# A change to a kernel

A Trainium2 kernel in Tile for eight cores. Each change is traced through the code before it is run; then its result is given, and at the end why.

## The inputs

From the reference program:

~~~python
kernel_name = 'mk_adaln_ffn_d2_seqx_r4_bd91c2'
~~~

The reference program's inputs, by name, type and shape, before any split over the cores:

~~~text
x: bfloat16 [128, 64, 1024]
cond_128: bfloat16 [128, 128]
fside_S_0: bfloat16 [64]
L0_cond_W0: bfloat16 [128, 128]
L0_cond_b0: bfloat16 [128]
L0_cond_W1: bfloat16 [128, 128]
L0_cond_b1: bfloat16 [128]
L0_cond_W2: bfloat16 [128, 8]
L0_cond_b2: bfloat16 [8]
L0_cond_weight: bfloat16 [8, 64, 64, 1]
L0_cond_bias_k: bfloat16 [8, 64]
L0_ffn_W_base: bfloat16 [1024, 1024]
L0_ffn_b_base: bfloat16 [1024]
L0_ffn_W_gate: bfloat16 [8, 1024]
L0_ffn_W_thr: bfloat16 [1, 1024]
L0_ffn_b_thr: bfloat16 [1]
L0_ffn_A: bfloat16 [8, 16, 1024]
L0_ffn_B: bfloat16 [8, 1024, 16]
L1_cond_weight: bfloat16 [64, 16, 9]
L1_cond_c_weight: bfloat16 [64, 128]
L1_ffn_gate_w: bfloat16 [8, 1024]
L1_ffn_base_w: bfloat16 [1024, 1024]
L1_ffn_base_b: bfloat16 [1024]
L1_ffn_lora_A: bfloat16 [8, 16, 1024]
L1_ffn_lora_B: bfloat16 [8, 1024, 16]
~~~

## The kernel

This version passes the check below.

~~~python
from contextlib import ExitStack
from concourse import bass, mybir
from concourse.libnrt import (
    PhysicalAddress,
    get_dma_mask_from_physical,
    logical_to_physical_core_id,
)
from concourse.masks import make_identity
ALU = mybir.AluOpType
ACTF = mybir.ActivationFunctionType
AX = mybir.AxisListType
BF = mybir.dt.bfloat16
F32 = mybir.dt.float32
U32 = mybir.dt.uint32
ET = mybir.EngineType
SHARD8 = ("core_a", "core_b", "hbm")
NT = 8
def input_shard_spec():
    return {
        "x": (SHARD8, None, None),
        "cond_128": (SHARD8, None),
        "L0_ffn_W_base": (SHARD8, None),
        "L1_ffn_base_w": (SHARD8, None),
    }
def _bc(ap, axis, n):
    ap = ap.unsqueeze(axis)
    shape = list(ap.shape)
    shape[axis] = n
    return ap.to_broadcast(shape)
def _rows(ap):
    return ap.rearrange("(m c) d -> c m d", c=16)
def kernel(tc, ins, outs):
    nc = tc.nc
    x, out = ins["x"], outs[0]
    xf = x[:, :, :].rearrange("b s d -> (b s) d")
    of = out[:, :, :].rearrange("b s d -> (b s) d")
    recv = nc.dram_tensor("recv_rows", [8, NT // 2, 128, 1024], BF)
    cdram = nc.dram_tensor("ctxrows", [16, 64], F32)
    pdram = nc.dram_tensor("toep", [16, 24 * 64], BF)
    with (
        tc.sbuf_pool(name="const", bufs=1) as cp,
        tc.sbuf_pool(name="work", bufs=2) as wp,
        tc.psum_pool(name="pacc", bufs=4) as pacc,
        tc.psum_pool(name="pye", bufs=2) as pye,
        tc.psum_pool(name="pg", bufs=2) as pg,
        ExitStack() as es,
    ):
        w1T = [cp.tile([128, 8, 512], BF, name=f"w1T{i}") for i in range(2)]
        w0T = [cp.tile([128, 8, 512], BF, name=f"w0T{h}") for h in range(2)]
        land = [
            (t, lo, lo + 512, cp.tile([128, 7, 512], BF, name=f"land{t}_{lo}"))
            for t in range(NT // 2, NT)
            for lo in (0, 512)
        ]
        cc = es.enter_context(
            tc.collective(
                replica_groups=[list(range(8))],
                shared_outs=[recv[:, :, :, :], *(w[:] for w in w0T + w1T)] + [buf[:] for *_, buf in land],
                sems=NT + 10,
            )
        )
        def ps_acc(dt=F32):
            return pacc.tile([128, 512 if dt == F32 else 1024], dt, name="acc", tag="acc")
        def ps_ye(dt=F32):
            return pye.tile([128, 512 if dt == F32 else 1024], dt, name="ye", tag="ye")
        def ps_g(dt=F32):
            return pg.tile([128, 512 if dt == F32 else 1024], dt, name="g", tag="g")
        es.enter_context(
            tc.manual_schedule(engines={ET.PE, ET.DVE, ET.Activation, ET.Pool, ET.SP})
        )
        emb = cp.tile([16, 128], BF, name="emb")
        xt = [None] * NT
        cW0 = cp.tile([128, 128], BF, name="cW0")
        cW1 = cp.tile([128, 128], BF, name="cW1")
        cW2 = cp.tile([128, 8], BF, name="cW2")
        cb0 = cp.tile([128, 1], BF, name="cb0")
        cb1 = cp.tile([128, 1], BF, name="cb1")
        cb2 = cp.tile([128, 8], BF, name="cb2")
        kw = cp.tile([64, 8, 64], BF, name="kw")
        kb = cp.tile([8, 64], BF, name="kb")
        w0n = cp.tile([128, 1024], BF, name="w0n")
        a0n = cp.tile([128, 1024], BF, name="a0n")
        a1n = cp.tile([128, 1024], BF, name="a1n")
        g0n = cp.tile([9, 1024], BF, name="g0n")
        bthr = cp.tile([128, 1], BF, name="bthr")
        b0n = cp.tile([128, 8, 8, 16], BF, name="b0n")
        b1n = cp.tile([128, 8, 8, 16], BF, name="b1n")
        pt = cp.tile([16, 24, 64], BF, name="pt")
        brow = cp.tile([1, 1024], BF, name="brow")
        bb1 = cp.tile([128, 1024], BF, name="bb1")
        ctx = cp.tile([128, 16, 64], F32, name="ctx")
        w1n = cp.tile([128, 1024], BF, name="w1n")
        g1n = cp.tile([8, 1024], BF, name="g1n")
        cvw = cp.tile([64, 16, 9], BF, name="cvw")
        ctw = cp.tile([64, 128], BF, name="ctw")
        fsb = cp.tile([16, 64], BF, name="fsb")
        ones = cp.tile([128, 128], BF, name="ones")
        dum = cp.tile([128, 2], F32, name="dum")
        ident = cp.tile([128, 128], BF, name="ident")
        iota = cp.tile([128, 8], F32, name="iota")
        mask = cp.tile([128, 2], F32, name="mask")
        nbthr = cp.tile([128, 1], F32, name="nbthr")
        xc = [cp.tile([128, 8, 130], BF, name=f"xc{i}") for i in range(3)]
        def load_x(t):
            xt[t] = wp.tile([128, 1024], BF, name="xt", bufs=6)
            nc.sync.dma_start(out=xt[t][:], in_=_rows(xf[t * 128 : (t + 1) * 128, :]))
        def load_b(bn, name):
            nc.sync.dma_start(
                out=bn[:].rearrange("j e q r -> j e (q r)"),
                in_=ins[name][:, :, :].rearrange("e (j q) r -> j e (q r)", q=8),
            )
        nc.vector.memset(dum[:], 0.0)
        nc.vector.memset(ones[:], 1.0)
        nc.vector.memset(pt[:], 0.0)
        make_identity(nc, ident[:])
        nc.scalar.activation(dum[:, 0:1], dum[:, 0:1], ACTF.Gelu)
        nc.sync.dma_start(out=emb[:], in_=ins["cond_128"][:, :])
        nc.sync.dma_start(out=cW0[:], in_=ins["L0_cond_W0"][:, :])
        nc.sync.dma_start(out=cb0[:], in_=ins["L0_cond_b0"][:].unsqueeze(1))
        nc.sync.dma_start(out=cW1[:], in_=ins["L0_cond_W1"][:, :])
        nc.sync.dma_start(
            out=kw[:], in_=ins["L0_cond_weight"][:, :, :, :].rearrange("k o i u -> o k (i u)")
        )
        nc.sync.dma_start(out=cW2[:], in_=ins["L0_cond_W2"][:, :])
        nc.gpsimd.dma_start(out=cb1[:], in_=ins["L0_cond_b1"][:].unsqueeze(1))
        nc.gpsimd.dma_start(out=cb2[:], in_=ins["L0_cond_b2"][:].partition_broadcast(128))
        nc.gpsimd.dma_start(out=kb[:], in_=ins["L0_cond_bias_k"][:, :])
        nc.gpsimd.dma_start(out=ctw[:], in_=ins["L1_cond_c_weight"][:, :])
        nc.gpsimd.dma_start(out=fsb[:], in_=ins["fside_S_0"][:].partition_broadcast(16))
        nc.gpsimd.dma_start(out=bthr[:], in_=ins["L0_ffn_b_thr"][:].partition_broadcast(128))
        nc.sync.dma_start(
            out=w0n[:], in_=ins["L0_ffn_W_base"][:, :].rearrange("(j r) d -> r j d", r=8)
        )
        load_x(0)
        nc.sync.dma_start(out=a0n[:], in_=ins["L0_ffn_A"][:, :, :].rearrange("e r d -> (e r) d"))
        nc.sync.dma_start(out=g0n[0:8, :], in_=ins["L0_ffn_W_gate"][:, :])
        nc.sync.dma_start(out=g0n[8:9, :], in_=ins["L0_ffn_W_thr"][:, :])
        nc.sync.dma_start(out=w1n[:], in_=ins["L1_ffn_base_w"][:, :])
        nc.sync.dma_start(out=brow[0:1, :], in_=ins["L0_ffn_b_base"][:].unsqueeze(0))
        nc.sync.dma_start(out=cvw[:], in_=ins["L1_cond_weight"][:, :, :])
        load_x(1)
        nc.gpsimd.iota(
            iota[:], pattern=[[1, 8]], base=0, channel_multiplier=0,
            allow_small_or_imprecise_dtypes=True,
        )
        for b in xc:
            nc.gpsimd.memset(b[0:64, :, 0:1], 0.0)
            nc.gpsimd.memset(b[64:128, :, 128:129], 0.0)
        def warm(n):
            p = ps_acc()
            for i in range(n):
                nc.tensor.matmul(p[:, 0:128], ones[:], ones[:], start=True, stop=True)
        warm(14)
        nc.vector.tensor_reduce(
            mask[:], ident[:].rearrange("p (c b g) -> p b c g", c=16, b=2), AX.XY, ALU.add
        )
        embT = cp.tile([128, 16], BF, name="embT")
        p = ps_g(BF)
        nc.tensor.transpose(p[:, 0:16], emb[:], ident[0:16, 0:16])
        nc.vector.tensor_copy(embT[:], p[:, 0:16])
        warm(5)
        h1 = cp.tile([128, 16], BF, name="h1")
        p = ps_g()
        nc.tensor.matmul(p[:, 0:16], cW0[:], embT[:], start=True, stop=True)
        nc.scalar.activation(h1[:], p[:, 0:16], ACTF.Gelu, bias=cb0[:])
        warm(6)
        h2 = cp.tile([128, 16], BF, name="h2")
        h2b = cp.tile([128, NT, 16, 2, 4], BF, name="h2b")
        p = ps_g()
        nc.tensor.matmul(p[:, 0:16], cW1[:], h1[:], start=True, stop=True)
        nc.scalar.activation(
            h2b[:, 0, :, :, :], _bc(_bc(p[:, 0:2], 1, 16), 3, 4), ACTF.Gelu, bias=cb1[:]
        )
        nc.scalar.activation(h2[:], p[:, 0:16], ACTF.Gelu, bias=cb1[:])
        nc.scalar.activation(dum[:, 1:2], h2[:, 0:1], ACTF.Exp)
        kwd = cp.tile([64, 8, 16, 2, 4], BF, name="kwd")
        for b in range(2):
            nc.vector.tensor_copy(kwd[:, :, :, b, :], kw[:].rearrange("o k (g c) -> o k c g", c=16))
        warm(8)
        kwT = cp.tile([128, 8, 64], F32, name="kwT")
        h2v = h2[:].rearrange("p (t b) -> p t b", b=2)
        lg = cp.tile([128, NT, 8], F32, name="lg")
        att = cp.tile([128, NT, 8], F32, name="att")
        mx = cp.tile([128, NT], F32, name="mx")
        sm = cp.tile([128, NT], F32, name="sm")
        mr = cp.tile([128, NT, 2], F32, name="mr")
        def att_logits(t0, t1, p):
            for t in range(t0, t1):
                nc.tensor.matmul(
                    p[:, t * 8 : (t + 1) * 8],
                    h2b[:, t, :, :, :].rearrange("p c b g -> p (c b g)"),
                    cW2[:], start=True, stop=True,
                )
            nc.vector.tensor_tensor(
                lg[:, t0:t1, :], p[:, t0 * 8 : t1 * 8].rearrange("p (t k) -> p t k", k=8),
                _bc(cb2[:], 1, t1 - t0), ALU.add,
            )
        att_logits(0, 1, ps_g())
        pk = ps_ye(BF)
        for k in range(8):
            nc.tensor.transpose(
                pk[:, k * 64 : (k + 1) * 64],
                kwd[:, k, :, :, :].rearrange("p c b g -> p (c b g)"),
                ident[0:64, 0:64],
            )
        nc.vector.reduce_max(mx[:, 0:1], lg[:, 0, :], AX.X, negate=True)
        nc.scalar.activation(
            att[:, 0, :], lg[:, 0, :], ACTF.Exp, bias=mx[:, 0:1], accum_out=sm[:, 0:1]
        )
        nc.vector.tensor_copy(
            kwT[:].rearrange("p k (c g) -> p k c g", c=16),
            pk[:, 0:512].rearrange("p (k g c) -> p k c g", k=8, g=4),
        )
        def att_scale(t0, t1):
            nc.vector.reciprocal(sm[:, t0:t1], sm[:, t0:t1])
            nc.vector.tensor_tensor(
                mr[:, t0:t1, :], _bc(mask[:], 1, t1 - t0), _bc(sm[:, t0:t1], 2, 2), ALU.mult
            )
        kbT = cp.tile([128, 8], F32, name="kbT")
        def aggregate(t, scale=None):
            prod = wp.tile([128, 8, 64], F32, name="prod", bufs=1)
            nc.vector.tensor_tensor(prod[:], kwT[:], _bc(att[:, t, :], 2, 64), ALU.mult)
            if scale:
                scale()
            pb = small("pb", 8)
            nc.vector.tensor_tensor(pb[:], att[:, t, :], kbT[:], ALU.mult)
            agw, agb = small("agw", 64), small("agb")
            nc.vector.tensor_reduce(agw[:], prod[:].rearrange("p k o -> p o k"), AX.X, ALU.add)
            nc.vector.tensor_reduce(agb[:], pb[:], AX.X, ALU.add)
            bd = wp.tile([128, 128], BF, name="bd")
            nc.vector.tensor_tensor(
                bd[:].rearrange("p (c b g) -> p c b g", c=16, b=2),
                _bc(agw[:].rearrange("p (c g) -> p c g", c=16), 2, 2),
                _bc(_bc(mr[:, t, :], 1, 16), 3, 4),
                ALU.mult,
            )
            dg = wp.tile([128, 128], BF, name="dg")
            nc.vector.tensor_scalar(dg[:], ident[:], agb[:], sm[:, t : t + 1], ALU.mult, ALU.mult)
            return bd, dg
        def small(name, n=1, dt=F32):
            return wp.tile([128, n], dt, name=name)
        def cond(t, bd, dg):
            yT = wp.tile([128, 8, 128], BF, name="yT")
            ps = []
            for h in range(2):
                p = ps_ye()
                for k in range(4):
                    kk = h * 4 + k
                    nc.tensor.matmul(
                        p[:, k * 128 : (k + 1) * 128],
                        xt[t][:, kk * 128 : (kk + 1) * 128], bd[:], start=True, stop=True,
                    )
                ps.append(p)
            pgb = ps_g()
            nc.tensor.matmul(pgb[:, 0:128], ones[:], dg[:], start=True, stop=True)
            agbc = wp.tile([128, 128], BF, name="agbc")
            nc.scalar.copy(agbc[:], pgb[:, 0:128])
            for h, p in enumerate(ps):
                nc.vector.tensor_tensor(
                    yT[:, h * 4 : h * 4 + 4, :], p[:].rearrange("p (k n) -> p k n", k=4),
                    _bc(agbc[:], 1, 4), ALU.add,
                )
            return yT
        def residual0(t):
            xb = wp.tile([128, 1024], F32, name="xb")
            nc.gpsimd.tensor_tensor(xb[:], xt[t][:], bb0[:], ALU.add)
            return xb
        def gate_pass(yT, ag, n):
            p = ps_g()
            for k in range(8):
                nc.tensor.matmul(
                    p[:, 0:n], yT[:, k, :], ag[:, k, 0:n], start=(k == 0), stop=(k == 7)
                )
            return p
        def weighted(p, scale, w):
            hw = wp.tile([128, 8, 16], BF, name="hw")
            nc.vector.scalar_tensor_tensor(
                hw[:], p[:, 0:128].rearrange("p (e r) -> p e r", e=8), scale[:], _bc(w[:], 2, 16),
                ALU.mult, ALU.mult,
            )
            return hw
        def transposed(hw):
            pt_ = ps_g(BF)
            nc.tensor.transpose(pt_[:, 0:128], hw[:].rearrange("p e r -> p (e r)"), ident[:])
            hwT = wp.tile([128, 128], BF, name="hwT")
            nc.scalar.copy(hwT[:], pt_[:, 0:128])
            return hwT
        def gate0_top(p):
            z = small("z")
            nc.scalar.activation(z[:], p[:, 136:137], ACTF.Exp, bias=nbthr[:], scale=-1.0)
            nm = small("nm")
            nc.vector.reduce_max(nm[:], p[:, 128:136], AX.X, negate=True)
            e, s = small("e", 8), small("s")
            nc.scalar.activation(e[:], p[:, 128:136], ACTF.Exp, bias=nm[:], accum_out=s[:])
            nc.vector.tensor_scalar(z[:], z[:], 1.0, None, ALU.add)
            nc.vector.reciprocal(z[:], z[:])
            return p, z, e, s
        def gate0_rest(p, z, e, s):
            nc.vector.tensor_scalar(z[:], z[:], s[:], 0.125, ALU.mult, ALU.mult)
            u, ws = small("u", 8), small("ws")
            nc.vector.tensor_scalar(u[:], e[:], z[:], 0.0, ALU.subtract, ALU.max)
            nc.vector.reduce_sum(ws[:], u[:], AX.X)
            nc.vector.scalar_tensor_tensor(ws[:], ws[:], 0.0, ws[:], ALU.is_equal, ALU.add)
            nc.vector.reciprocal(ws[:], ws[:])
            return weighted(p, ws, u)
        def gate1_top(p):
            m8, i8 = small("m8", 8), small("i8", 8, U32)
            nc.vector.max(m8[:], p[:, 128:136])
            d = small("d")
            nc.vector.tensor_tensor(d[:], m8[:, 1:2], m8[:, 0:1], ALU.subtract)
            ee = small("ee")
            nc.scalar.activation(ee[:], d[:], ACTF.Exp)
            nc.vector.max_index(i8[:], m8[:], p[:, 128:136])
            fi = small("fi", 2)
            nc.vector.tensor_copy(fi[:], i8[:, 0:2])
            one, two = small("one", 8), small("two", 8)
            nc.vector.tensor_scalar(one[:], iota[:], fi[:, 0:1], 2.0, ALU.is_equal, ALU.mult)
            nc.vector.tensor_scalar(two[:], iota[:], fi[:, 1:2], 2.0, ALU.is_equal, ALU.mult)
            return p, ee, one, two
        def gate1_rest(p, ee, one, two):
            d = small("d2")
            nc.vector.tensor_scalar(d[:], ee[:], 1.0, None, ALU.add)
            w = small("w1", 8)
            nc.vector.scalar_tensor_tensor(w[:], two[:], ee[:], one[:], ALU.mult, ALU.add)
            nc.vector.reciprocal(d[:], d[:])
            return weighted(p, d, w)
        def base(yT, rhs, h, middle=None, at=4, more=()):
            p = ps_acc()
            for k in range(8):
                for m, i in ((middle, at), *more):
                    if k == i and m:
                        m()
                nc.tensor.matmul(p[:], yT[:, k, :], rhs(k, h), start=(k == 0), stop=False)
            return p
        def rhs0(k, h):
            return w0T[h][:, :, k * 64 : (k + 1) * 64].rearrange("p b (r j) -> p r b j", r=4)
        def rhs1(k, h):
            kk = k % 4
            return w1T[k // 4][:, h * 4 : h * 4 + 4, kk * 128 : (kk + 1) * 128]
        def lora(p, hwT, bt, h):
            nc.tensor.matmul(p[:], hwT[:], bt[:, h * 512 : (h + 1) * 512], start=False, stop=True)
        def evac0(h, p, x1, xb):
            xbv = xb[:].rearrange("p (j r) -> p r j", r=8)
            nc.vector.tensor_tensor(
                x1[:, h * 4 : h * 4 + 4, :], p[:].rearrange("p (r j) -> p r j", r=4),
                xbv[:, h * 4 : h * 4 + 4, :], ALU.add,
            )
        def shuffle(t, h, x1):
            X = xc[t % 3]
            for r in range(4 * h, 4 * h + 4):
                lo = 0 if r < 4 else 1
                q = 4 + r if r < 4 else r - 4
                (nc.sync if h else nc.gpsimd).dma_start(
                    out=X[q * 16 : q * 16 + 16, :, lo : lo + 128], in_=x1[:, r, :]
                )
        def residual1(x1):
            x1b = wp.tile([128, 8, 128], F32, name="x1b", bufs=3)
            nc.gpsimd.tensor_tensor(
                x1b[:], x1[:], bb1[:].rearrange("p (j r) -> p r j", r=8), ALU.add
            )
            return x1b
        def conv(t):
            X = xc[t % 3]
            y1 = wp.tile([128, 8, 128], BF, name="y1")
            for b in range(2):
                p = ps_ye()
                for g in range(4):
                    for i in range(2):
                        nc.tensor.matmul(
                            p[:, g * 128 : (g + 1) * 128],
                            X[:, b * 4 + g, i : i + 128],
                            tz[i][:, :, g * 16 : (g + 1) * 16],
                            start=(i == 0), stop=(i == 1),
                        )
                nc.vector.tensor_tensor(
                    y1[:].rearrange("p r (o b g) -> p b g r o", b=2, g=4)[:, b],
                    p[:].rearrange("p (g r o) -> p g r o", g=4, r=8),
                    _bc(ctx[:, 2 * t + b, :].rearrange("p (g o) -> p g o", g=4), 2, 8),
                    ALU.add,
                )
            return y1
        def evac1(p, o, x1b, lo, hi):
            xv = x1b[:].rearrange("p r j -> p j r")
            nc.vector.tensor_tensor(
                o[:, lo:hi].rearrange("p (j r) -> p j r", r=8),
                p[:, 0 : hi - lo].rearrange("p (j r) -> p j r", r=8),
                xv[:, lo // 8 : hi // 8, :], ALU.add,
            )
        done = cc.sems[NT + 9]
        counts = {}
        def send(o, lo, hi, place, sem, first=False, own=False):
            for arm in tc.SwitchCoreId([ET.Pool], n=256):
                r = arm.logical % 8
                if r == 0:
                    if first:
                        cc.wait_entry_barrier(synchronizes=[recv[:, :, :, :]])
                    cc.wait_inc(sem, 4 * 8 + 3 * 16, acquire=[place(0)])
                    continue
                dst = logical_to_physical_core_id(arm.logical - r, arm.node_id_4, trn_type="TRN2")
                pa = PhysicalAddress.from_phys(dst, node_id=arm.node_id_4)
                mask = get_dma_mask_from_physical(arm.pa.phys, dst)
                counts[arm.logical] = bin(mask).count("1")
                cc.remote_dma(
                    place(r), o[:, lo:hi], remote_sem=sem,
                    pid=pa.pnc, routing_id=pa.rid, dma_engine_mask=mask,
                    **(dict(local_sem=done) if own else {}),
                )
        def in_dram(t):
            return lambda r: _rows(recv[r, t, :, :]) if r else recv[1:8, t, :, :]
        def in_sbuf(buf):
            return lambda r: buf[:, r - 1, :] if r else buf[:]
        ofr = of.rearrange("(r n) d -> r n d", r=8)
        def on_rank0(engine):
            return (a for a in tc.SwitchCoreId([engine], n=256) if a.logical % 8 == 0)
        def store_own(t, o, lo, hi):
            for _ in on_rank0(ET.SP):
                nc.sync.dma_start(out=_rows(ofr[0, t * 128 : (t + 1) * 128, lo:hi]), in_=o[:, lo:hi])
        def store_dram(t):
            for _ in on_rank0(ET.SP):
                for r in range(1, 8):
                    nc.sync.dma_start(out=ofr[r, t * 128 : (t + 1) * 128, :], in_=recv[r, t, :, :])
        def store_sbuf(place, engine, queue, ranks):
            t, lo, hi, buf = place
            for _ in on_rank0(engine):
                for r in ranks:
                    queue.dma_start(
                        out=_rows(ofr[r, t * 128 : (t + 1) * 128, lo:hi]), in_=buf[:, r - 1, :]
                    )
        def gate_weights(an, gn, ng, name, perm, copy, pool=ps_g):
            ag = cp.tile([128, 8, 144], BF, name=name)
            if perm:
                asrc = an[:].rearrange("p (j r) -> p r j", r=8)
                gsrc = gn[:].rearrange("p (j r) -> p r j", r=8)
                blk = lambda s, k: s[:, 7 - k, :]
            else:
                asrc, gsrc = an[:], gn[:]
                blk = lambda s, k: s[:, k * 128 : (k + 1) * 128]
            p = pool(BF)
            for k in range(8):
                nc.tensor.transpose(p[:, k * 128 : (k + 1) * 128], blk(asrc, k), ident[:])
            copy(ag[:, :, 0:128], p[:].rearrange("p (k j) -> p k j", k=8))
            p = pool(BF)
            for k in range(8):
                nc.tensor.transpose(p[:, k * 16 : k * 16 + ng], blk(gsrc, k), ident[0:ng, 0:ng])
            copy(
                ag[:, :, 128 : 128 + ng],
                p[:, 0:128].rearrange("p (k j) -> p k j", k=8)[:, :, 0:ng],
            )
            return ag
        def lora_permute(bn):
            bq = wp.tile([128, 8, 8, 16], BF, name="bq")
            nc.gpsimd.tensor_copy(bq[:], bn[:].rearrange("j e q r -> j q e r"))
            return bq
        def lora_b(bq, name, natural, copy, pool=ps_ye):
            bt = cp.tile([128, 1024], BF, name=name)
            p = pool(BF)
            for q in range(8):
                nc.tensor.transpose(
                    p[:, q * 128 : (q + 1) * 128], bq[:, q, :, :].rearrange("p e r -> p (e r)"), ident[:]
                )
            if natural:
                copy(bt[:].rearrange("p (j q) -> p q j", q=8), p[:].rearrange("p (q j) -> p q j", q=8))
            else:
                copy(bt[:], p[:])
            return bt
        act, dve = nc.scalar.copy, nc.vector.tensor_copy
        local = cc.sems[NT + 6]
        def spread(dst, src, sem):
            cc.remote_dma_broadcast_einops(
                dst[:], src, remote_sem=cc.sems[sem], repeat="R p c -> S p R c", local_sem=local
            )
            cc.wait_inc(cc.sems[sem], 16, acquire=[dst[:]])
        kbd = cp.tile([8, 16, 2, 4], BF, name="kbd")
        for b in range(2):
            nc.gpsimd.tensor_copy(kbd[:, :, b, :], kb[:].rearrange("k (g c) -> k c g", c=16))
        w0mine = cp.tile([128, 2, 512], BF, name="w0mine")
        p = ps_acc(BF)
        for k in range(8):
            nc.tensor.transpose(
                p[:, k * 128 : (k + 1) * 128], w0n[:, k * 128 : (k + 1) * 128], ident[:]
            )
        for h, copy in enumerate((dve, act)):
            copy(
                w0mine[:, h, :].rearrange("p (k c) -> p k c", k=8),
                p[:].rearrange("p (k h c) -> p h k c", k=8, h=2)[:, h],
            )
        for h in range(2):
            spread(w0T[h], w0mine[:, h, :], NT + 2 + h)
        for b in range(2):
            nc.gpsimd.tensor_copy(h2b[:, 1:NT, :, b, :], _bc(_bc(h2v[:, 1:NT, b], 2, 16), 3, 4))
        p = ps_ye(BF)
        nc.tensor.transpose(p[:, 0:8], kbd[:].rearrange("p c b g -> p (c b g)"), ident[0:8, 0:8])
        def first_scale():
            nc.vector.reciprocal(sm[:, 0:1], sm[:, 0:1])
            nc.vector.tensor_copy(kbT[:], p[:, 0:8])
            nc.vector.tensor_tensor(mr[:, 0, :], mask[:], _bc(sm[:, 0], 1, 2), ALU.mult)
        bd, dg = aggregate(0, first_scale)
        warm(6)
        ag0 = gate_weights(a0n, g0n, 9, "ag0", False, act)
        att_logits(1, NT, ps_acc())
        l, a = lg[:, 1:NT, :], att[:, 1:NT, :]
        nc.vector.tensor_reduce(mx[:, 1:NT], l, AX.X, ALU.max)
        nc.vector.tensor_tensor(l, l, _bc(mx[:, 1:NT], 2, 8), ALU.subtract)
        yT = cond(0, bd, dg)
        nc.scalar.activation(a, l, ACTF.Exp)
        p = ps_g(BF)
        nc.tensor.transpose(p[:, 0:64], ctw[:], ident[0:64, 0:64])
        ctT = cp.tile([128, 64], BF, name="ctT")
        act(ctT[:], p[:, 0:64])
        cs = cp.tile([16, 64], F32, name="cs")
        p = ps_g(BF)
        for k in range(9):
            nc.tensor.transpose(p[0:16, k * 64 : (k + 1) * 64], cvw[:, :, k], ident[0:64, 0:64])
        nc.scalar.copy(pt[:, 7:16, :], p[0:16, 0:576].rearrange("p (k o) -> p k o", k=9))
        nc.sync.dma_start(out=pdram[:, :], in_=pt[:].rearrange("p k o -> p (k o)"))
        load_b(b0n, "L0_ffn_B")
        load_x(2)
        nc.sync.dma_start(out=a1n[:], in_=ins["L1_ffn_lora_A"][:, :, :].rearrange("e r d -> (e r) d"))
        nc.sync.dma_start(out=g1n[:], in_=ins["L1_ffn_gate_w"][:, :])
        load_b(b1n, "L1_ffn_lora_B")
        tz = [cp.tile([128, 8, 64], BF, name=f"tz{i}") for i in range(2)]
        for i in range(2):
            win = pdram[:, i * 512 : i * 512 + 512]
            nc.sync.dma_start(
                out=tz[i][:].rearrange("p k o -> p (k o)"),
                in_=bass.AP(win.tensor, win.offset, [[64, 8], [24 * 64, 16], [1, 512]]),
            )
        p = ps_g()
        nc.tensor.matmul(p[0:16, 0:64], embT[:], ctT[:], start=True, stop=True)
        act(cs[:], p[0:16, 0:64])
        nc.gpsimd.tensor_tensor(cs[:], cs[:], fsb[:], ALU.add)
        nc.gpsimd.dma_start(out=cdram[:, :], in_=cs[:])
        cflat = cdram[:, :].rearrange("b o -> (b o)")
        nc.sync.dma_start(out=ctx[:].rearrange("p b o -> p (b o)"), in_=cflat.partition_broadcast(128))
        bb0 = cp.tile([128, 1024], BF, name="bb0")
        for h in range(2):
            p = ps_acc()
            nc.tensor.matmul(
                p[:], ones[0:1, :], brow[:, h * 512 : (h + 1) * 512], start=True, stop=True
            )
            nc.scalar.copy(bb0[:, h * 512 : (h + 1) * 512], p[:])
        w1mine = cp.tile([128, 1024], BF, name="w1mine")
        p = ps_ye(BF)
        w1r = w1n[:].rearrange("p (j r) -> p r j", r=8)
        for k in range(8):
            nc.tensor.transpose(p[:, k * 128 : (k + 1) * 128], w1r[:, 7 - k, :], ident[:])
        act(w1mine[:], p[:])
        nc.vector.tensor_scalar(nbthr[:], bthr[:], -1.0, None, ALU.mult)
        xb = residual0(0)
        g = gate_pass(yT, ag0, 137)
        pa0 = base(yT, rhs0, 0)
        nc.vector.tensor_reduce(sm[:, 1:NT], a, AX.X, ALU.add)
        att_scale(1, NT)
        bd, dg = aggregate(1)
        top0 = gate0_top(g)
        yT_next = cond(1, bd, dg)
        hw = gate0_rest(*top0)
        bq0 = lora_permute(b0n)
        spread(w1T[0], w1mine[:, 0:512], NT)
        bq1 = lora_permute(b1n)
        bd, dg = aggregate(2)
        pa1 = base(yT, rhs0, 1)
        yT = yT_next
        ready = (pa0, pa1, xb)
        places = list(land)
        sems = [cc.sems[i] for i in range(NT + 9) if i not in (NT, NT + 2, NT + 3, NT + 4, NT + 6)]
        x1b, y1, top1 = {}, {}, {}
        def layer0_end(t, pa, hwT, xb, h, x1):
            lora(pa, hwT, bt0, h)
            evac0(h, pa, x1, xb)
            shuffle(t, h, x1)
        steps = [(1, None)] + [(t, t - 2) for t in range(2, NT)] + [(None, NT - 2), (None, NT - 1)]
        hw1, outs_of = {}, {}
        def second_gate(u):
            top = gate1_top(gate_pass(y1[u], ag1, 136))
            return lambda: hw1.__setitem__(u, gate1_rest(*top))
        def finish(h, q, u, o, hwT, after=None):
            place = places.pop(0)
            lo, hi = place[1:3]
            lora(q, hwT, bt1, h)
            evac1(q, o, x1b[u], lo, hi)
            send(o, lo, hi, in_sbuf(place[3]), sems.pop(0), own=u >= NT - 2)
            def stores():
                store_own(u, o, lo, hi)
                if u > NT // 2:
                    store_sbuf(place, ET.SP, nc.sync, range(1, 4))
                    store_sbuf(place, ET.Pool, nc.gpsimd, range(4, 8))
            stores() if after is None else after.append(stores)
        for n, (t, u) in enumerate(steps):
            box, rest = [], None
            ahead = u is not None and NT // 2 <= u < NT - 1
            split = u == NT // 2 + 1
            if u is not None and 1 <= u <= NT // 2:
                store_dram(u - 1)
            elif u == NT // 2 + 1:
                for i in range(2):
                    store_sbuf(land[i], ET.SP, nc.sync, range(1, 4))
            if t is not None:
                g = gate_pass(yT, ag0, 137)
                if t != 2:
                    xb = residual0(t)
                if split:
                    store_sbuf(land[0], ET.Pool, nc.gpsimd, range(4, 8))
                if n == 0:
                    bt0 = lora_b(bq0, "bt0", False, lambda dst, src: nc.scalar.mul(dst, src, 2.0))
                    hwT = transposed(hw)
                hw = gate0_rest(*gate0_top(g))
                if split:
                    o = outs_of[u] = wp.tile([128, 1024], BF, name="o")
                    q0 = base(y1[u], rhs1, 0, lambda: box.append(transposed(hw1[u])), 6)
                pa = [base(yT, rhs0, 0)]
                if split:
                    hwT5 = box.pop()
                    after = []
                    finish(0, q0, u, o, hwT5, after)
                    store_sbuf(land[1], ET.Pool, nc.gpsimd, range(4, 8))
            if n == 0:
                x1 = wp.tile([128, 8, 128], BF, name="x1")
                pa0, pa1, xb0 = ready
                layer0_end(0, pa0, hwT, xb0, 0, x1)
                layer0_end(0, pa1, hwT, xb0, 1, x1)
                load_x(3)
                nc.sync.dma_start(out=bb1[:], in_=ins["L1_ffn_base_b"][:].partition_broadcast(128))
                x1_first = x1
                ag1 = gate_weights(a1n, g1n, 8, "ag1", True, act, ps_ye)
            if u is not None and u not in y1:
                y1[u] = conv(u)
            if t is not None:
                def halfway():
                    box.append(transposed(hw))
                    if n == 0:
                        box.append(cond(t + 1, bd, dg))
                pa.append(base(yT, rhs0, 1, halfway))
                if u is not None and u not in hw1:
                    rest = second_gate(u)
                x1 = wp.tile([128, 8, 128], BF, name="x1")
                layer0_end(t, pa[0], box[0], xb, 0, x1)
                lora(pa[1], box[0], bt0, 1)
                if rest:
                    rest()
                evac0(1, pa[1], x1, xb)
                shuffle(t, 1, x1)
                if n == 0:
                    spread(w1T[1], w1mine[:, 512:1024], NT + 4)
                    xb = residual0(2)
                    x1b[0] = residual1(x1_first)
                else:
                    x1b[t] = residual1(x1)
                if split:
                    for store in after:
                        store()
                if n == 1:
                    x1b[1] = residual1(x1_second)
                x1_second = x1
                if t + 1 < NT:
                    yT = cond(t + 1, bd, dg) if n else box[1]
            elif u not in hw1:
                second_gate(u)()
            if t is not None:
                if 4 < t + 3 < NT:
                    load_x(t + 3)
                if t + 2 < NT:
                    bd, dg = aggregate(t + 2)
            if n == 0:
                load_x(4)
                bt1 = lora_b(bq1, "bt1", True, act, ps_acc)
                continue
            if n == 1:
                cc.wait_inc(
                    local, 4 * nc.gpsimd.remote_dma_broadcast_local_sem_inc,
                    acquire_for_writing=[w0mine[:], w1mine[:]], block_collective=True,
                )
            last = u == NT - 1
            middle = lambda: box.append(transposed(hw1[u]))
            if not split:
                o = outs_of[u] = wp.tile([128, 1024], BF, name="o")
                q0 = base(y1[u], rhs1, 0)
            if u < NT // 2:
                q1 = base(y1[u], rhs1, 1, middle)
                hwT1 = box[-1]
                for h, q in enumerate((q0, q1)):
                    lora(q, hwT1, bt1, h)
                    evac1(q, o, x1b[u], h * 512, h * 512 + 512)
                send(o, 0, 1024, in_dram(u), sems.pop(0), first=(u == 0))
                store_own(u, o, 0, 1024)
                continue
            if last:
                q1 = base(
                    y1[u], rhs1, 1, middle, 1, [(lambda: finish(0, q0, u, o, box[-1]), 3)]
                )
                finish(1, q1, u, o, box[-1])
                continue
            if split:
                box = [hwT5]
            else:
                middle()
            def halfway():
                if not split:
                    finish(0, q0, u, o, box[-1])
                y1[u + 1] = conv(u + 1)
            q1 = base(y1[u], rhs1, 1, halfway, 0 if split else 4)
            finish(1, q1, u, o, box[-1])
            second_gate(u + 1)()
        for arm in tc.SwitchCoreId([ET.Pool], n=256):
            if arm.logical % 8:
                cc.wait_inc(
                    done, 4 * counts[arm.logical], block_collective=True,
                    acquire_for_writing=[outs_of[NT - 2][:], outs_of[NT - 1][:]],
                )
~~~

## The check

Each version is built for the chip and then run in the instruction-level simulator with its race detector on. The run must end, and the outputs must be finite and agree with the reference within bounds. A version can fail by a data race, a semaphore race, a deadlock, NaN or inf, wrong values, a read of memory that it has not written, or a refusal by the build. The simulator fills memory that was never written with NaN and refuses most reads of bytes that still belong to an earlier tile. Tile gives a tile its slot at its first write; tiles of one tag take their slots in the order in which the code first writes them, while other ready work may be reordered; a deadlock over slots is found when the kernel is built.

## Change 1, to the kernel above

~~~diff
--- before.py
+++ after.py
@@ -14,6 +14,7 @@
 U32 = mybir.dt.uint32
 ET = mybir.EngineType
 SHARD8 = ("core_a", "core_b", "hbm")
+GROUPS = ((1, 2, 3), (4, 5), (6, 7))
 NT = 8
 def input_shard_spec():
     return {
@@ -48,15 +49,20 @@
         w1T = [cp.tile([128, 8, 512], BF, name=f"w1T{i}") for i in range(2)]
         w0T = [cp.tile([128, 8, 512], BF, name=f"w0T{h}") for h in range(2)]
         land = [
-            (t, lo, lo + 512, cp.tile([128, 7, 512], BF, name=f"land{t}_{lo}"))
+            (t, lo, lo + 512, [
+                (ranks, cp.tile([128, len(ranks), 512], BF, name=f"land{t}_{lo}_{ranks[0]}"))
+                for ranks in GROUPS
+            ])
             for t in range(NT // 2, NT)
             for lo in (0, 512)
         ]
         cc = es.enter_context(
             tc.collective(
                 replica_groups=[list(range(8))],
-                shared_outs=[recv[:, :, :, :], *(w[:] for w in w0T + w1T)] + [buf[:] for *_, buf in land],
-                sems=NT + 10,
+                shared_outs=[recv[:, :, :, :], *(w[:] for w in w0T + w1T)] + [
+                    buf[:] for *_, parts in land for _, buf in parts
+                ],
+                sems=NT + 10 + NT * len(GROUPS) - NT,
             )
         )
         def ps_acc(dt=F32):
@@ -388,27 +394,38 @@
             )
         done = cc.sems[NT + 9]
         counts = {}
-        def send(o, lo, hi, place, sem, first=False, own=False):
+        def engines(src, dst):
+            mask = get_dma_mask_from_physical(src, dst)
+            return mask, 4 * bin(mask).count("1")
+        def send(o, lo, hi, parts, first=False, own=False):
             for arm in tc.SwitchCoreId([ET.Pool], n=256):
                 r = arm.logical % 8
+                phys = lambda k: logical_to_physical_core_id(
+                    arm.logical - r + k, arm.node_id_4, trn_type="TRN2"
+                )
                 if r == 0:
                     if first:
                         cc.wait_entry_barrier(synchronizes=[recv[:, :, :, :]])
-                    cc.wait_inc(sem, 4 * 8 + 3 * 16, acquire=[place(0)])
+                    for ranks, sem, _, whole in parts:
+                        inc = sum(engines(phys(k), arm.pa.phys)[1] for k in ranks)
+                        cc.wait_inc(sem, inc, acquire=[whole])
                     continue
-                dst = logical_to_physical_core_id(arm.logical - r, arm.node_id_4, trn_type="TRN2")
+                dst = phys(0)
                 pa = PhysicalAddress.from_phys(dst, node_id=arm.node_id_4)
-                mask = get_dma_mask_from_physical(arm.pa.phys, dst)
-                counts[arm.logical] = bin(mask).count("1")
+                mask, counts[arm.logical] = engines(arm.pa.phys, dst)
+                ((sem, place),) = [(e, p(r)) for ranks, e, p, _ in parts if r in ranks]
                 cc.remote_dma(
-                    place(r), o[:, lo:hi], remote_sem=sem,
+                    place, o[:, lo:hi], remote_sem=sem,
                     pid=pa.pnc, routing_id=pa.rid, dma_engine_mask=mask,
                     **(dict(local_sem=done) if own else {}),
                 )
         def in_dram(t):
-            return lambda r: _rows(recv[r, t, :, :]) if r else recv[1:8, t, :, :]
-        def in_sbuf(buf):
-            return lambda r: buf[:, r - 1, :] if r else buf[:]
+            return [(range(1, 8), sems.pop(0), lambda r: _rows(recv[r, t, :, :]), recv[1:8, t, :, :])]
+        def in_sbuf(parts):
+            return [
+                (ranks, sems.pop(0), lambda r, k=ranks[0], buf=buf: buf[:, r - k, :], buf[:])
+                for ranks, buf in parts
+            ]
         ofr = of.rearrange("(r n) d -> r n d", r=8)
         def on_rank0(engine):
             return (a for a in tc.SwitchCoreId([engine], n=256) if a.logical % 8 == 0)
@@ -420,11 +437,12 @@
                 for r in range(1, 8):
                     nc.sync.dma_start(out=ofr[r, t * 128 : (t + 1) * 128, :], in_=recv[r, t, :, :])
         def store_sbuf(place, engine, queue, ranks):
-            t, lo, hi, buf = place
+            t, lo, hi, parts = place
+            src = {r: buf[:, r - rs[0], :] for rs, buf in parts for r in rs}
             for _ in on_rank0(engine):
                 for r in ranks:
                     queue.dma_start(
-                        out=_rows(ofr[r, t * 128 : (t + 1) * 128, lo:hi]), in_=buf[:, r - 1, :]
+                        out=_rows(ofr[r, t * 128 : (t + 1) * 128, lo:hi]), in_=src[r]
                     )
         def gate_weights(an, gn, ng, name, perm, copy, pool=ps_g):
             ag = cp.tile([128, 8, 144], BF, name=name)
@@ -563,7 +581,9 @@
         yT = yT_next
         ready = (pa0, pa1, xb)
         places = list(land)
-        sems = [cc.sems[i] for i in range(NT + 9) if i not in (NT, NT + 2, NT + 3, NT + 4, NT + 6)]
+        sems = [
+            s for i, s in enumerate(cc.sems) if i not in (NT, NT + 2, NT + 3, NT + 4, NT + 6, NT + 9)
+        ]
         x1b, y1, top1 = {}, {}, {}
         def layer0_end(t, pa, hwT, xb, h, x1):
             lora(pa, hwT, bt0, h)
@@ -579,7 +599,7 @@
             lo, hi = place[1:3]
             lora(q, hwT, bt1, h)
             evac1(q, o, x1b[u], lo, hi)
-            send(o, lo, hi, in_sbuf(place[3]), sems.pop(0), own=u >= NT - 2)
+            send(o, lo, hi, in_sbuf(place[3]), own=u >= NT - 2)
             def stores():
                 store_own(u, o, lo, hi)
                 if u > NT // 2:
@@ -681,24 +701,24 @@
                 for h, q in enumerate((q0, q1)):
                     lora(q, hwT1, bt1, h)
                     evac1(q, o, x1b[u], h * 512, h * 512 + 512)
-                send(o, 0, 1024, in_dram(u), sems.pop(0), first=(u == 0))
+                send(o, 0, 1024, in_dram(u), first=(u == 0))
                 store_own(u, o, 0, 1024)
                 continue
             if last:
                 q1 = base(
-                    y1[u], rhs1, 1, middle, 1, [(lambda: finish(0, q0, u, o, box[-1]), 3)]
+                    y1[u], rhs1, 1, middle, 0, [(lambda: finish(0, q0, u, o, box[-1]), 2)]
                 )
                 finish(1, q1, u, o, box[-1])
                 continue
+            following = lambda: y1.__setitem__(u + 1, conv(u + 1))
             if split:
                 box = [hwT5]
+                q1 = base(y1[u], rhs1, 1, following, 0)
             else:
                 middle()
-            def halfway():
-                if not split:
-                    finish(0, q0, u, o, box[-1])
-                y1[u + 1] = conv(u + 1)
-            q1 = base(y1[u], rhs1, 1, halfway, 0 if split else 4)
+                q1 = base(
+                    y1[u], rhs1, 1, lambda: finish(0, q0, u, o, box[-1]), 2, [(following, 4)]
+                )
             finish(1, q1, u, o, box[-1])
             second_gate(u + 1)()
         for arm in tc.SwitchCoreId([ET.Pool], n=256):
~~~

### Trace

1. The diff, in order.
- `GROUPS = ((1, 2, 3), (4, 5), (6, 7))`: new constant.
- `land`: one `[128, 7, 512]` tile per half row block becomes three tiles of 3, 2 and 2 ranks. `shared_outs` flattens them. `sems` goes from 18 to 8+10+24-8 = 34.
- New `engines(src, dst)` returns the mask and `4 * bin(mask).count("1")`. `send` takes `parts`, rank 0 waits once per part, and `counts` takes the second value of `engines`.
- `in_dram` and `in_sbuf` return lists of `(ranks, sem, place, whole)` and pop semaphores themselves.
- `store_sbuf` looks up `src[r]`.
- The `sems` list is all of `cc.sems` minus indices 8, 10, 11, 12, 14, 17.
- `finish` and the DRAM call drop the `sems.pop(0)` argument.
- The tail of the loop moves `middle` and `finish` to other `k` positions.

2. Space and names. Old bytes per partition for a land entry: 7*512*2 = 7168. New: 3072+2048+2048 = 7168. The total does not grow. Names such as `land4_0_1`, `land4_0_4`, `land4_0_6` are distinct. Closed.

3. Semaphore supply. The sends are u = 0..3 through DRAM, one semaphore each (4), and u = 4..7 with two halves of three groups each (24), so 28. The list holds 34-6 = 28. The passing list held 17-5 = 12 for 4+8 sends. All 28 are distinct, and none is a `spread` semaphore (8, 10, 11, 12), `local` (14) or `done` (17). The Trainium skill's overview page gives 256 hardware semaphores per core, of which some are reserved; 34 is below that. Closed.

4. Are the list-comprehension lambdas bound to the right buffers? `lambda r, k=ranks[0], buf=buf: buf[:, r - k, :]` binds by default arguments. Rank 1 gives index 0 of the first tile, rank 3 index 2, rank 5 index 1 of the second, rank 7 index 1 of the third. All are in bounds. `src = {r: buf[:, r - rs[0], :] ...}` gives the same indices on the read side, so 1..3 come from the first tile and 4..7 from the other two. Every sender finds exactly one part, because the groups are disjoint and cover 1..7. For DRAM, `range(1, 8)` holds every sender. Closed by the indices.

5. Does the loop reordering break a read? For `last`, `middle` now runs before k = 0 and `finish` of half 0 before k = 2. `box[-1]` is therefore filled before it is read. For the non-split, non-last u, `middle()` runs first, `finish` at k = 2 and `following` at k = 4; `y1[u + 1]` is set before `second_gate(u + 1)()`. For `split`, `following` stays at k = 0 as `halfway` was. q0 and q1 are two of the four `acc` buffers, and `conv` takes from the two `ye` buffers, each read by its own DVE add. No added instruction waits on one placed behind it on the PE: `lora` for q0 needs `hwT`, whose transpose precedes it. Closed.

6. Receive counts. The passing line is `cc.wait_inc(sem, 4 * 8 + 3 * 16, acquire=[place(0)])`: seven senders give 80, that is four of 8 and three of 16. The new lines are `inc = sum(engines(phys(k), arm.pa.phys)[1] for k in ranks)` with `engines` returning four times the popcount P. Is what one `remote_dma` adds to the remote semaphore P or 4P?
- If P is 8 for four peers and 16 for three, then P each fits 80, and the new wait for DRAM is 4*80 = 320.
- If P is 2 and 4, then 4P each fits 80, and the new wait is 80.
The body of `get_dma_mask_from_physical` is left out, so another count has to help.

7. The local count. The unchanged end of the kernel is `cc.wait_inc(done, 4 * counts[arm.logical], ...)`. Which sends raise `done`? Those with `own=u >= NT - 2`: u = 6 halves 0 and 1, and u = 7 halves 0 and 1, four sends per core. In the passing code `counts` is P, so the wait is 4P: four sends at P each. The same reading fits `4 * nc.gpsimd.remote_dma_broadcast_local_sem_inc` for the four `spread` calls. So a send adds one per engine in its mask. The skill's DMA page says the same in general: each participating engine's last descriptor is a +1 write to the semaphore.

8. With one per engine, a remote semaphore also rises by P per send, and 80 is 4*8+3*16 in mask bits exactly. The new code then waits for 4P:
- u = 0: seven sends raise the semaphore to 80 in all; the wait asks for 320. No other send uses that semaphore, since `sems.pop(0)` hands each out once.
- u = 4, half 0, group (4, 5): two sends give P4+P5; the wait asks 4*(P4+P5).
- End: `counts` is now 4P, so `4 * counts` is 16P, against four sends giving 4P.

9. Does the other reading of step 6 rescue it? If the remote side rose by 4P and the local side by P, the receive waits would hold, but the last wait would still ask 16P of a semaphore that ends at 4P. Only if local increments were also 4P would both hold, and then the passing code's final wait would have been met by the first of the four sends, leaving it no guard over the two `o` tiles it acquires. That reading fits the printed lines poorly.

10. Who is stuck? Rank 0's Pool queue stops at the wait for u = 0, after the entry barrier. Its later work on Pool (`residual0`, `shuffle` for h = 0, the stores for ranks 4..7) sits behind that wait, and `store_dram(0)` on SP needs the acquired `recv`. Other ranks stop at the final `done` wait. Nothing later raises either semaphore.

11. Weighing. Indices, semaphore supply, space and the new PE order all hold. The factor `4 *` in `engines` multiplies both the receive counts and, together with the untouched `4 * counts`, the final local count. The first wait met is rank 0's for the u = 0 rows, asking 320 where 80 arrive; the final wait fails on every core but rank 0 under either likely reading. The forecast is a hang. The doubt left is the unseen popcount of the mask.

Verdict before the run: it deadlocks (chance of passing: 13 in 100).

### Result

The version deadlocked.

~~~text
concourse.bass_interp.DeadlockException: Deadlock detected!
 Core 2 deadlocked waiting for Sem97 (barrier_Pool_Activation_PE_DVE_SP_release), sem=0 is_ge 1 in instruction I-45708
 Core 2 deadlocked waiting for Sem97 (barrier_Pool_Activation_PE_DVE_SP_release), sem=0 is_ge 1 in instruction I-45710
~~~

## Trying a fix

Step 8 found it: `engines` returns 4P. Likely Core 2, a rank other than 0, holds its Pool at `done`, asking 16P where 4P arrive. So Sem97, the barrier release, stays 0 at I-45708 and I-45710. The `done` line itself is not printed.

~~~diff
--- before.py
+++ after.py
@@ -397,5 +397,5 @@
         def engines(src, dst):
             mask = get_dma_mask_from_physical(src, dst)
-            return mask, 4 * bin(mask).count("1")
+            return mask, bin(mask).count("1")
         def send(o, lo, hi, parts, first=False, own=False):
             for arm in tc.SwitchCoreId([ET.Pool], n=256):
~~~

`counts` is P again, so `4 * counts` meets four owned sends. The seven receive counts likely sum to 80, the passing total, and each group waits for its own senders. The main doubt is whether a remote increment is P: four peers of 8 and three of 16 suit it. The three-way landing tiles and moved `finish` calls have not been shown to pass, which leaves a smaller risk. Chance of passing: 84 in 100.

The patched version passed the check.

The run confirms that `bin(mask).count("1")` fits both the receive counts and `done`, which settles the doubt in the forecast; it was not run on a chip. The patch cures the fault, adds no order and keeps the three landing tiles, their semaphores and the moved `finish` calls. Dividing only the final wait by 4 would have left the receive counts too high.

## Why change 1 failed

The rule is that a wait may ask for no more than the increments sent to its semaphore; it comes from the code's own counts. Before the change, the bit count went only into `4 * counts[arm.logical]`, where the 4 stands for the four `own` sends, and the receive side used its own constant, `4 * 8 + 3 * 16`. The `done` wait has `block_collective=True`, so it really holds Pool. A plain `wait_inc`, as on rank 0, does not; it holds the accesses to its buffers. On a chip the same waits would never be met and the run would time out (not run).

The trace in hindsight. The forecast of a hang was right. Steps 7 and 8 decided it: four `own` sends at P against 16P, and 80 against 320.

Step 10 is false in "Rank 0's Pool queue stops at the wait for u = 0" and in "sits behind that wait": a plain `wait_inc` executes nothing and holds no engine; the readers of `recv`, the SP copies of `store_dram(0)`, wait. The Pool stores for ranks 4 to 7 could not run either, and each also waits for the count of its own landing tile. Its line on the other ranks stands, since that wait has `block_collective=True`. Step 11's "The first wait met is rank 0's" holds only if it means those SP reads, not a stop of Pool at the `wait_inc`.

Step 6 left the unprinted mask function open, and steps 6 and 9 left open what a send adds; the patched version, which passes with plain bit counts, bears out that a send counts P on both sides.

To carry over. When a constant wait count is replaced by a helper, recompute every wait that uses its value, including an untouched one that already multiplies by the number of sends, against the increments really sent.
